# A change to a kernel

A Trainium2 kernel in Tile. Each change is traced through the code before it is run; then its result is given, and at the end why.

## The inputs

From the reference program:

~~~python
kernel_name = 'mk_adj_resnorm_d2_adj_512_022de6'
def setup_inputs(seed: int = 0):
    np.random.seed(seed)
    _w = jnp.asarray
    def _rec_inputs():
        import jax
        import jax.numpy as jnp
        _gk = jax.random.key(seed)
        x = -0.0002928 + 1 * jax.random.normal(jax.random.fold_in(_gk, 1), (32, 512, 512), jnp.float32)
        _w = (1.0 + jnp.arange(512, dtype=jnp.float32)) ** -0.5
        _w = _w / _w.mean()
        _pij = jnp.clip(0.03125 * _w[:, None] * _w[None, :], 0.0, 1.0)
        _a = jax.random.uniform(jax.random.fold_in(_gk, 2), (512, 512)) < _pij
        _a = jnp.logical_or(_a, jnp.eye(512, dtype=bool))
        _af = _a.astype(jnp.float32)
        adj = _af
        return x, adj
    x, adj = _rec_inputs()
    def _L0_gnn_setup():
        import jax, jax.numpy as jnp
        import numpy as np
        B, N, D = (4, 2048, 512)
        H, HD = (8, 64)
        key = jax.random.key(seed)
        ks = jax.random.split(key, 6)
        x = jax.random.normal(ks[0], (B, N, D), dtype=jnp.float32)
        adj = (jax.random.uniform(ks[1], (N, N)) < 0.1).astype(jnp.float32)
        adj = jnp.maximum(adj, jnp.eye(N, dtype=jnp.float32))
        s = 0.02
        Wq = jax.random.normal(ks[2], (D, H * HD), dtype=jnp.float32) * s
        Wk = jax.random.normal(ks[3], (D, H * HD), dtype=jnp.float32) * s
        Wv = jax.random.normal(ks[4], (D, H * HD), dtype=jnp.float32) * s
        bq = jnp.zeros((H * HD,), dtype=jnp.float32)
        bk = jnp.zeros((H * HD,), dtype=jnp.float32)
        bv = jnp.zeros((H * HD,), dtype=jnp.float32)
        return {'x': x, 'adj': adj, 'Wq': Wq, 'bq': bq, 'Wk': Wk, 'bk': bk, 'Wv': Wv, 'bv': bv}
    _L0_gnn_all = _L0_gnn_setup()
    _L0_gnn_in = {k: v for k, v in _L0_gnn_all.items() if k in ('Wq', 'bq', 'Wk', 'bk', 'Wv', 'bv', )}
    del _L0_gnn_all
    def _L1_gnn_setup():
        import jax, jax.numpy as jnp
        import numpy as np
        B, N, F_IN, F_OUT = (16, 2048, 512, 512)
        key = jax.random.key(seed)
        k1, k2, k3 = jax.random.split(key, 3)
        x = jax.random.normal(k1, (B, N, F_IN), dtype=jnp.float32)
        adj = jax.random.uniform(k2, (N, N), dtype=jnp.float32)
        bound = np.sqrt(6.0 / F_OUT)
        weight = jax.random.uniform(k3, (F_IN, F_OUT), dtype=jnp.float32, minval=-bound, maxval=bound)
        bias = jnp.zeros((F_OUT,), dtype=jnp.float32)
        return {'x': x, 'adj': adj, 'weight': weight, 'bias': bias}
    _L1_gnn_all = _L1_gnn_setup()
    _L1_gnn_in = {k: v for k, v in _L1_gnn_all.items() if k in ('weight', 'bias', )}
    del _L1_gnn_all
    return {
        "x": x,
        "adj": adj,
        "L0_gnn_Wq": _L0_gnn_in["Wq"],
        "L0_gnn_bq": _L0_gnn_in["bq"],
        "L0_gnn_Wk": _L0_gnn_in["Wk"],
        "L0_gnn_bk": _L0_gnn_in["bk"],
        "L0_gnn_Wv": _L0_gnn_in["Wv"],
        "L0_gnn_bv": _L0_gnn_in["bv"],
        "L1_gnn_weight": _L1_gnn_in["weight"],
        "L1_gnn_bias": _L1_gnn_in["bias"],
    }
~~~

## The kernel

This version passes the check below.

~~~python
from contextlib import ExitStack
import concourse.bass as bass
import concourse.tile as tile
from concourse import mybir
from concourse.bass import ts
from concourse.masks import make_identity
from concourse._compat import with_exitstack
F32 = mybir.dt.float32
I32 = mybir.dt.int32
F32R = mybir.dt.float32r
AF = mybir.ActivationFunctionType
ALU = mybir.AluOpType
AX = mybir.AxisListType
P = 128
H = 8
HD = 64
EPS = 1e-5
MASKED = -1e9
TINY = 1.1754943508222875e-38
CUT = 60.0
INV_LOW, INV_HIGH = 1e-25, 1e25
@with_exitstack
def unshifted(
    ctx: ExitStack,
    tc: tile.TileContext,
    x: bass.AP,
    adj: bass.AP,
    Wq: bass.AP,
    bq: bass.AP,
    Wk: bass.AP,
    bk: bass.AP,
    Wv: bass.AP,
    bv: bass.AP,
    W1: bass.AP,
    b1: bass.AP,
    out: bass.AP,
):
    nc = tc.nc
    B, N, D = x.shape
    NT = N // P
    DT = D // P
    G = H // 2
    SCALE = 1.0 / HD**0.5
    consts = ctx.enter_context(tc.tile_pool(name="consts", bufs=1))
    acts = ctx.enter_context(tc.tile_pool(name="acts", bufs=2))
    work = ctx.enter_context(tc.tile_pool(name="work", bufs=2))
    small = ctx.enter_context(tc.tile_pool(name="small", bufs=3))
    ps_mm = ctx.enter_context(tc.tile_pool(name="ps_mm", bufs=2, space=bass.MemoryType.PSUM))
    ps_sc = ctx.enter_context(tc.tile_pool(name="ps_sc", bufs=2, space=bass.MemoryType.PSUM))
    ps_sm = ctx.enter_context(tc.tile_pool(name="ps_sm", bufs=1, space=bass.MemoryType.PSUM))
    ps_av = ctx.enter_context(tc.tile_pool(name="ps_av", bufs=1, space=bass.MemoryType.PSUM))
    X = {}
    def load_x(b):
        X[b] = acts.tile([P, 16, DT, 32], F32, name="x", bufs=1)
        for q in range(4):
            nc.sync.dma_start(
                X[b][32 * q : 32 * (q + 1)],
                x[b][:, ts(q, P)].rearrange("(k s) (t r) -> s k t r", s=32, r=32),
            )
    XR = {}
    def load_residual(b):
        XR[b] = acts.tile([P, NT, D], F32, name="xr", bufs=1)
        nc.sync.dma_start(XR[b], x[b].rearrange("(t p) d -> p t d", p=P))
    def load_blocked(w, name, engine):
        t = consts.tile([P, DT, w.shape[1]], F32, name=name)
        for q in range(4):
            engine.dma_start(t[32 * q : 32 * (q + 1)], w[ts(q, P), :].rearrange("(t r) o -> r t o", r=32))
        return t
    def load_weight(w, name, pool=consts):
        t = pool.tile([P, DT, w.shape[1]], F32, name=name)
        nc.sync.dma_start(t, w.rearrange("(t p) o -> p t o", p=P))
        return t
    def load_row(v, name):
        t = consts.tile([P, v.shape[0]], F32, name=name)
        nc.sync.dma_start(t, bass.AP(tensor=v.tensor, offset=v.offset, ap=[[0, P], [1, v.shape[0]]]))
        return t
    def load_column(v, name):
        t = consts.tile([P, DT], F32, name=name)
        nc.sync.dma_start(t, v.rearrange("(t p) -> p t", p=P))
        return t
    load_x(0)
    wv = load_blocked(Wv, "wv", nc.scalar)
    bv_r = load_row(bv, "bv_r")
    bk_c = load_column(bk, "bk_c")
    bq_c = load_column(bq, "bq_c")
    wk = load_blocked(Wk, "wk", nc.sync)
    wq = load_blocked(Wq, "wq", nc.scalar)
    adj_sb = acts.tile([P, NT, N], F32, name="xr", bufs=1)
    nc.sync.dma_start(adj_sb, adj.rearrange("(t p) o -> p t o", p=P))
    w1 = load_weight(W1, "w1")
    b1_r = load_row(b1, "b1_r")
    if B > 1:
        load_x(1)
    ident = consts.tile([P, P], F32, name="ident")
    make_identity(nc, ident)
    minus_half = consts.tile([P, NT], F32, name="minus_half")
    nc.gpsimd.memset(minus_half, -0.5)
    sel = consts.tile([P, 2, 32], F32, name="sel")
    nc.gpsimd.memset(sel, 0.0)
    for c in range(2):
        nc.gpsimd.memset(sel[:, c, c : c + 1], 1.0)
    bq_s = consts.tile([P, DT], F32, name="bq_s")
    nc.vector.tensor_scalar(bq_s, bq_c, SCALE, None, op0=ALU.mult)
    INV = consts.tile([P, B, NT, H], F32, name="inv")
    maskT = consts.tile([P, NT, N], F32, name="maskT")
    adjT = consts.tile([P, NT, N], F32R, name="adjT")
    dis = consts.tile([P, NT], F32, name="dis")
    lost = consts.tile([P, NT], F32, name="lost")
    def adjacency():
        for m in range(NT):
            p = ps_mm.tile([P, N], F32, name="mm")
            for n in range(NT):
                nc.tensor.transpose(p[:, ts(n, P)], adj_sb[:, n, ts(m, P)], ident)
            nc.vector.tensor_scalar(maskT[:, m, :], p, 0.0, MASKED, op0=ALU.is_equal, op1=ALU.mult)
            nc.vector.tensor_copy(adjT[:, m, :], p)
            off = work.tile([P, N], F32, name="off", tag="e", bufs=3)
            nc.vector.tensor_tensor(off, p, adjT[:, m, :], ALU.not_equal)
            nc.vector.tensor_reduce(lost[:, m : m + 1], off, AX.X, ALU.add)
        deg = consts.tile([P, NT], F32, name="deg")
        nc.vector.tensor_reduce(deg, adj_sb, AX.X, ALU.add)
        pos = consts.tile([P, NT], F32, name="pos")
        nc.vector.tensor_scalar(pos, deg, 0.0, None, op0=ALU.is_gt)
        safe = consts.tile([P, NT], F32, name="safe")
        nc.vector.tensor_scalar(safe, deg, TINY, None, op0=ALU.max)
        root = consts.tile([P, NT], F32, name="root")
        nc.gpsimd.tensor_tensor(root, safe, minus_half, ALU.pow)
        nc.vector.tensor_mul(dis, root, pos)
    QT, KT, V = {}, {}, {}
    def project(b):
        xb = X[b]
        xT = acts.tile([P, DT, N], F32, name="xT", tag="T", bufs=2)
        def turn(d):
            nc.vector.transpose(xT[:, d, :].rearrange("p (k s) -> p k s", s=32), xb[:, :, d, :])
        def heads(w, bias, scale, to, name, o):
            to[b, o] = acts.tile([P, N], F32, name=name, bufs=5)
            p = ps_mm.tile([P, N], F32, name="mm")
            for d in range(DT):
                nc.tensor.matmul(p, w[:, d, ts(o, P)], xT[:, d, :], start=d == 0, stop=d == DT - 1)
            nc.scalar.activation(to[b, o], p, AF.Identity, bias=bias[:, o : o + 1], scale=scale)
        def value(n):
            if n == 0:
                V[b] = acts.tile([P, NT, D], F32, name="v")
            p = ps_mm.tile([P, D], F32, name="mm")
            for d in range(DT):
                nc.tensor.matmul(p, xT[:, d, ts(n, P)], wv[:, d, :], start=d == 0, stop=d == DT - 1)
            nc.vector.tensor_add(V[b][:, n, :], p, bv_r)
        pieces = [(0.01, turn, (d,)) for d in range(DT)]
        pieces += [(4, value, (n,)) for n in range(NT)]
        for o in range(DT):
            pieces.append((4, heads, (wk, bk_c, 1.0, KT, "kT", o)))
            pieces.append((4, heads, (wq, bq_s, SCALE, QT, "qT", o)))
        return pieces
    E, ACC, AV, SM, YT, X1, HI, LO = {}, {}, {}, {}, {}, {}, {}, {}
    def scores(s):
        b, g, jj = s
        E[s] = work.tile([P, 2, 2, N], F32, name="e", bufs=3)
        for l in range(2):
            j = 2 * jj + l
            e = E[s][:, l]
            p = ps_sc.tile([P, 2, N], F32, name="sc")
            for k in range(2):
                r = slice(k * HD, (k + 1) * HD)
                nc.tensor.matmul(p[:, k, :], KT[b, g][r, ts(j, P)], QT[b, g][r, :], start=True, stop=True)
            nc.vector.scalar_tensor_tensor(
                e, p, CUT, maskT[:, j, None, :].to_broadcast([P, 2, N]), op0=ALU.min, op1=ALU.add
            )
            nc.scalar.activation(e, e, AF.Exp)
        if jj == 0:
            ACC[b, g] = work.tile([P, 2, N], F32, name="acc", bufs=3)
            nc.gpsimd.tensor_add(ACC[b, g], E[s][:, 0], E[s][:, 1])
        else:
            for l in range(2):
                nc.gpsimd.tensor_add(ACC[b, g], ACC[b, g], E[s][:, l])
    def values(s):
        b, g, jj = s
        e = E.pop(s)
        if jj == 0:
            AV[b, g] = ps_av.tile([P, N], F32, name="av")
        av = AV[b, g]
        for l in range(2):
            j = 2 * jj + l
            for k in range(2):
                nc.tensor.matmul(
                    av[k * HD : (k + 1) * HD, :], V[b][:, j, ts(2 * g + k, HD)], e[:, l, k, :],
                    start=j == 0, stop=j == NT - 1,
                )
        if jj == 0:
            return
        yb = work.tile([P, 4, NT, 32], F32, name="yb", bufs=2)
        nc.vector.transpose(
            yb.rearrange("p l i s -> p i l s"), av.rearrange("p (i r l) -> p i l r", i=NT, l=4)
        )
        if g == 0:
            YT[b] = acts.tile([P, 2 * H, NT, 32], F32, name="yT", bufs=1)
        for q in range(4):
            nc.sync.dma_start(
                YT[b][:, 4 * g + q].rearrange("p i s -> p (i s)"),
                yb[32 * q : 32 * (q + 1)].rearrange("r l i s -> r l (i s)"),
            )
    def sums(b, c):
        if c == 0:
            SM[b] = ps_sm.tile([P, N], F32, name="sm")
        for q in range(4):
            nc.tensor.matmul(
                SM[b][32 * q : 32 * (q + 1), :], sel[:, c, :], ACC[b, 2 * c + q // 2][:, q % 2, :],
                start=c == 0, stop=c == 1,
            )
    def layer_norm(to, y):
        st = small.tile([P, 6], F32, name="st")
        nc.vector.bn_stats(st, y)
        mv = small.tile([P, 2], F32, name="mv")
        nc.vector.bn_aggr(mv, st)
        ve = small.tile([P, 1], F32, name="ve")
        nc.vector.tensor_scalar(ve, mv[:, 1:2], EPS, None, op0=ALU.add)
        rstd = small.tile([P, 1], F32, name="rstd")
        nc.gpsimd.tensor_tensor(rstd, ve, minus_half[:, 0:1], ALU.pow)
        nc.vector.tensor_scalar(to, y, mv[:, 0:1], rstd, op0=ALU.subtract, op1=ALU.mult)
    def finish(b):
        def inverse():
            sT = work.tile([P, N], F32, name="sT", bufs=1)
            nc.vector.tensor_scalar(sT, SM.pop(b), 1e-36, None, op0=ALU.max)
            p = ps_mm.tile([P, NT, 4, 32], F32, name="mm")
            for i in range(NT):
                nc.tensor.transpose(p[:, i].rearrange("p q r -> p (q r)"), sT[:, ts(i, P)], ident)
            for c in range(2):
                nc.vector.reciprocal(INV[:, b, :, 4 * c : 4 * (c + 1)], p[:, :, :, c])
        def norm(i):
            if i == 0:
                X1[b] = acts.tile([P, NT, D], F32, name="x1", bufs=1)
                HI[b] = acts.tile([P, NT, D], F32R, name="hi", bufs=1)
                LO[b] = acts.tile([P, NT, D], F32R, name="lo", bufs=1)
            y = work.tile([P, D], F32, name="y")
            nc.vector.tensor_mul(
                y.rearrange("p (h c s) -> p h c s", h=H, s=32),
                YT[b][:, :, i, :].rearrange("p (h c) s -> p h c s", h=H),
                INV[:, b, i, :, None, None].to_broadcast([P, H, 2, 32]),
            )
            nc.gpsimd.tensor_add(y, y, XR[b][:, i, :])
            x1 = X1[b][:, i, :]
            layer_norm(x1, y)
            d = dis[:, i : i + 1]
            nc.scalar.activation(HI[b][:, i, :], x1, AF.Copy, scale=d)
            nc.vector.scalar_tensor_tensor(LO[b][:, i, :], x1, d, HI[b][:, i, :], op0=ALU.mult, op1=ALU.subtract)
            nc.gpsimd.tensor_add(x1, x1, b1_r)
        return [(1, inverse, ())] + [(0.01, norm, (i,)) for i in range(NT)]
    def convolve(b):
        Z = {}
        def first(d):
            if d == 0:
                Z[0] = acts.tile([P, DT, N], F32, name="zT", tag="T", bufs=2)
            p = ps_mm.tile([P, N], F32, name="mm")
            for m in range(NT):
                nc.tensor.matmul(p, HI[b][:, m, ts(d, P)], adjT[:, m, :], start=m == 0, stop=False)
                nc.tensor.matmul(p, LO[b][:, m, ts(d, P)], adjT[:, m, :], start=False, stop=m == NT - 1)
            nc.scalar.copy(Z[0][:, d, :], p)
        def second(n):
            p = ps_mm.tile([P, D], F32, name="mm")
            for d in range(DT):
                nc.tensor.matmul(p, Z[0][:, d, ts(n, P)], w1[:, d, :], start=d == 0, stop=d == DT - 1)
            y = work.tile([P, D], F32, name="y")
            nc.vector.scalar_tensor_tensor(
                y, p, dis[:, n : n + 1], X1[b][:, n, :], op0=ALU.mult, op1=ALU.add
            )
            ob = work.tile([P, D], F32, name="ob")
            layer_norm(ob, y)
            nc.sync.dma_start(out[b, ts(n, P), :], ob)
        return [(2, first, (d,)) for d in range(DT)] + [(4, second, (n,)) for n in range(NT)]
    def run(pieces, share=1.0):
        due = share * sum(c for c, _, _ in pieces)
        done = 0
        while pieces and done < due:
            c, f, args = pieces.pop(0)
            f(*args)
            done += c
    steps = [(b, g, jj) for b in range(B) for g in range(G) for jj in range(2)]
    S = len(steps)
    PER = 2 * G
    run(project(0))
    adjacency()
    side = []
    for k in range(S + 2):
        b, at = divmod(k, PER)
        if at == 0 and b and b <= B:
            load_residual(b - 1)
        if at == 2:
            run(side)
            ahead = project(b + 1) if b + 1 < B else []
            early = DT + NT + 4
            side = ahead[:early]
            if b:
                side = finish(b - 1) + side + convolve(b - 1)
            side = side + ahead[early:]
            if b + 2 < B:
                load_x(b + 2)
        if k < S:
            scores(steps[k])
        if 1 <= k <= S:
            values(steps[k - 1])
        if k >= 2:
            pb, pg, pj = steps[k - 2]
            if pj == 1 and pg % 2:
                sums(pb, pg // 2)
        run(side, 1.0 / (PER - (at - 2) % PER))
    run(side)
    for f in (finish, convolve):
        run(f(B - 1))
    inv = INV.rearrange("p b i h -> p (b i h)")
    low = work.tile([P, B * NT * H], F32, name="low", tag="e", bufs=3)
    nc.vector.tensor_scalar(low, inv, INV_LOW, None, op0=ALU.is_gt)
    fine = work.tile([P, B * NT * H], F32, name="fine", tag="e", bufs=3)
    nc.vector.tensor_scalar(fine, inv, INV_HIGH, None, op0=ALU.is_lt)
    nc.vector.tensor_mul(fine, fine, low)
    count = small.tile([P, 1], F32, name="count")
    nc.vector.tensor_reduce(count, fine, AX.X, ALU.add)
    more = small.tile([P, 1], F32, name="more")
    nc.vector.tensor_reduce(more, lost, AX.X, ALU.add)
    nc.vector.tensor_sub(count, count, more)
    ones = small.tile([P, 1], F32, name="ones")
    nc.vector.memset(ones, 1.0)
    p = ps_mm.tile([1, 1], F32, name="mm")
    nc.tensor.matmul(p, count, ones, start=True, stop=True)
    bad = small.tile([1, 1], I32, name="bad")
    nc.vector.tensor_scalar(bad, p, -1.0, float(P * B * NT * H), op0=ALU.mult, op1=ALU.add)
    return nc.values_load(bad, min_val=0, max_val=P * B * NT * H + N * N)
@with_exitstack
def general(
    ctx: ExitStack,
    tc: tile.TileContext,
    x: bass.AP,
    adj: bass.AP,
    Wq: bass.AP,
    bq: bass.AP,
    Wk: bass.AP,
    bk: bass.AP,
    Wv: bass.AP,
    bv: bass.AP,
    W1: bass.AP,
    b1: bass.AP,
    out: bass.AP,
):
    nc = tc.nc
    B, N, D = x.shape
    NT = N // P
    DT = D // P
    SCALE = 1.0 / HD**0.5
    consts = ctx.enter_context(tc.tile_pool(name="consts", bufs=1))
    acts = ctx.enter_context(tc.tile_pool(name="acts", bufs=2))
    work = ctx.enter_context(tc.tile_pool(name="work", bufs=3))
    small = ctx.enter_context(tc.tile_pool(name="small", bufs=4))
    ps_mm = ctx.enter_context(tc.tile_pool(name="ps_mm", bufs=2, space=bass.MemoryType.PSUM))
    ps_sc = ctx.enter_context(tc.tile_pool(name="ps_sc", bufs=2, space=bass.MemoryType.PSUM))
    ps_tr = ctx.enter_context(tc.tile_pool(name="ps_tr", bufs=2, space=bass.MemoryType.PSUM))
    ps_av = ctx.enter_context(tc.tile_pool(name="ps_av", bufs=2, space=bass.MemoryType.PSUM))
    X = {}
    def load_x(b):
        X[b] = acts.tile([P, NT, D], F32, name="x")
        nc.sync.dma_start(X[b], x[b].rearrange("(t p) d -> p t d", p=P))
    def load_weight(w, name, pool=consts):
        t = pool.tile([P, DT, w.shape[1]], F32, name=name)
        nc.sync.dma_start(t, w.rearrange("(t p) o -> p t o", p=P))
        return t
    def load_row(v, name):
        t = consts.tile([P, v.shape[0]], F32, name=name)
        nc.sync.dma_start(t, bass.AP(tensor=v.tensor, offset=v.offset, ap=[[0, P], [1, v.shape[0]]]))
        return t
    def load_column(v, name):
        t = consts.tile([P, DT], F32, name=name)
        nc.sync.dma_start(t, v.rearrange("(t p) -> p t", p=P))
        return t
    load_x(0)
    wq = load_weight(Wq, "wq")
    wk = load_weight(Wk, "wk")
    bk_c = load_column(bk, "bk_c")
    bq_c = load_column(bq, "bq_c")
    wv = load_weight(Wv, "wv")
    bv_r = load_row(bv, "bv_r")
    adj_sb = load_weight(adj, "ob", acts)
    w1 = load_weight(W1, "w1")
    b1_r = load_row(b1, "b1_r")
    ident = consts.tile([P, P], F32, name="ident")
    make_identity(nc, ident)
    minus_half = consts.tile([P, NT], F32, name="minus_half")
    nc.gpsimd.memset(minus_half, -0.5)
    bq_s = consts.tile([P, DT], F32, name="bq_s")
    nc.vector.tensor_scalar(bq_s, bq_c, SCALE, None, op0=ALU.mult)
    mask = consts.tile([P, NT, N], F32, name="mask")
    nc.vector.tensor_scalar(mask, adj_sb, 0.0, MASKED, op0=ALU.is_equal, op1=ALU.mult)
    naT = consts.tile([P, NT, N], F32, name="naT")
    def norm_adj():
        deg = consts.tile([P, NT], F32, name="deg")
        nc.vector.tensor_reduce(deg, adj_sb, AX.X, ALU.add)
        pos = consts.tile([P, NT], F32, name="pos")
        nc.vector.tensor_scalar(pos, deg, 0.0, None, op0=ALU.is_gt)
        safe = consts.tile([P, NT], F32, name="safe")
        nc.vector.tensor_scalar(safe, deg, TINY, None, op0=ALU.max)
        root = consts.tile([P, NT], F32, name="root")
        nc.gpsimd.tensor_tensor(root, safe, minus_half, ALU.pow)
        dis = consts.tile([P, NT], F32, name="dis")
        nc.vector.tensor_mul(dis, root, pos)
        for n in range(NT):
            nc.vector.tensor_scalar(adj_sb[:, n, :], adj_sb[:, n, :], dis[:, n : n + 1], None, op0=ALU.mult)
        for m in range(NT):
            p = ps_mm.tile([P, N], F32, name="mm")
            for n in range(NT):
                nc.tensor.transpose(p[:, ts(n, P)], adj_sb[:, n, ts(m, P)], ident)
            nc.vector.tensor_scalar(naT[:, m, :], p, dis[:, m : m + 1], None, op0=ALU.mult)
    QT, KT, V = {}, {}, {}
    def project(b):
        xb = X[b]
        xT = acts.tile([P, DT, N], F32, name="xT", bufs=1)
        for d in range(DT):
            p = ps_mm.tile([P, N], F32, name="mm")
            for n in range(NT):
                nc.tensor.transpose(p[:, ts(n, P)], xb[:, n, ts(d, P)], ident)
            nc.scalar.copy(xT[:, d, :], p)
        QT[b] = acts.tile([P, DT, N], F32, name="qT")
        KT[b] = acts.tile([P, DT, N], F32, name="kT")
        V[b] = acts.tile([P, NT, D], F32, name="v")
        for w, bias, scale, to in ((wk, bk_c, 1.0, KT[b]), (wq, bq_s, SCALE, QT[b])):
            for o in range(DT):
                p = ps_mm.tile([P, N], F32, name="mm")
                for d in range(DT):
                    nc.tensor.matmul(p, w[:, d, ts(o, P)], xT[:, d, :], start=d == 0, stop=d == DT - 1)
                nc.scalar.activation(to[:, o, :], p, AF.Identity, bias=bias[:, o : o + 1], scale=scale)
        for n in range(NT):
            p = ps_mm.tile([P, D], F32, name="mm")
            for d in range(DT):
                nc.tensor.matmul(p, xT[:, d, ts(n, P)], wv[:, d, :], start=d == 0, stop=d == DT - 1)
            nc.vector.tensor_add(V[b][:, n, :], p, bv_r)
    E, ET, SUMS, AV, X1 = {}, {}, {}, {}, {}
    def scores(s):
        b, i, h = s
        r = slice((h % 2) * HD, (h % 2 + 1) * HD)
        p = ps_sc.tile([P, N], F32, name="sc")
        nc.tensor.matmul(p, QT[b][r, h // 2, ts(i, P)], KT[b][r, h // 2, :], start=True, stop=True)
        neg = work.tile([P, N], F32, name="neg")
        low = small.tile([P, 1], F32, name="low")
        nc.vector.tensor_tensor_reduce(
            neg, p, mask[:, i, :], scale=-1.0, scalar=3.4028234663852886e38, op0=ALU.add, op1=ALU.min, accum_out=low
        )
        if h == 0:
            SUMS[b, i] = small.tile([P, H], F32, name="sums")
        E[s] = work.tile([P, N], F32, name="e", bufs=4)
        nc.scalar.activation(
            E[s], neg, AF.Exp, bias=low, scale=-1.0, accum_out=SUMS[b, i][:, h : h + 1]
        )
    def turn(s):
        e = E.pop(s)
        p = ps_tr.tile([P, NT, P], F32, name="tr")
        for j in range(NT):
            nc.tensor.transpose(p[:, j, :], e[:, ts(j, P)], ident)
        ET[s] = work.tile([P, NT, P], F32, name="eT")
        if s[2] % 2:
            nc.vector.tensor_copy(ET[s], p)
        else:
            nc.scalar.copy(ET[s], p)
    def layer_norm(to, y):
        st = small.tile([P, 6], F32, name="st")
        nc.vector.bn_stats(st, y)
        mv = small.tile([P, 2], F32, name="mv")
        nc.vector.bn_aggr(mv, st)
        ve = small.tile([P, 1], F32, name="ve")
        nc.vector.tensor_scalar(ve, mv[:, 1:2], EPS, None, op0=ALU.add)
        rstd = small.tile([P, 1], F32, name="rstd")
        nc.gpsimd.tensor_tensor(rstd, ve, minus_half[:, 0:1], ALU.pow)
        nc.vector.tensor_scalar(to, y, mv[:, 0:1], rstd, op0=ALU.subtract, op1=ALU.mult)
    def values(s):
        b, i, h = s
        if h == 0:
            AV[b, i] = ps_av.tile([P, H, HD], F32, name="av")
        av = AV[b, i]
        et = ET.pop(s)
        for j in range(NT):
            nc.tensor.matmul(
                av[:, h, :], et[:, j, :], V[b][:, j, ts(h, HD)], start=j == 0, stop=j == NT - 1
            )
        if h < H - 1:
            return
        inv = small.tile([P, H], F32, name="inv")
        nc.vector.reciprocal(inv, SUMS.pop((b, i)))
        y = work.tile([P, D], F32, name="y")
        nc.vector.tensor_mul(
            y.rearrange("p (h d) -> p h d", h=H), av, inv[:, :, None].to_broadcast([P, H, HD])
        )
        nc.gpsimd.tensor_add(y, y, X[b][:, i, :])
        if i == 0:
            X1[b] = acts.tile([P, NT, D], F32, name="x1")
        layer_norm(X1[b][:, i, :], y)
    def convolve(b):
        x1 = X1.pop(b)
        zT = acts.tile([P, DT, N], F32, name="zT", bufs=1)
        for d in range(DT):
            p = ps_mm.tile([P, N], F32, name="mm")
            for m in range(NT):
                nc.tensor.matmul(p, x1[:, m, ts(d, P)], naT[:, m, :], start=m == 0, stop=m == NT - 1)
            nc.scalar.copy(zT[:, d, :], p)
        ob = acts.tile([P, NT, D], F32, name="ob")
        for n in range(NT):
            xb1 = work.tile([P, D], F32, name="xb1", bufs=2)
            nc.gpsimd.tensor_add(xb1, x1[:, n, :], b1_r)
            p = ps_mm.tile([P, D], F32, name="mm")
            for d in range(DT):
                nc.tensor.matmul(p, zT[:, d, ts(n, P)], w1[:, d, :], start=d == 0, stop=d == DT - 1)
            y = work.tile([P, D], F32, name="y")
            nc.vector.tensor_add(y, p, xb1)
            layer_norm(ob[:, n, :], y)
        nc.sync.dma_start(out[b].rearrange("(t p) d -> p t d", p=P), ob)
    steps = [(b, i, h) for b in range(B) for i in range(NT) for h in range(H)]
    S = len(steps)
    PER = NT * H
    project(0)
    norm_adj()
    for k in range(S + 3):
        if k < S:
            b, at = divmod(k, PER)
            if at == PER // 2 and b + 1 < B:
                project(b + 1)
            scores(steps[k])
        if 2 <= k < S + 2:
            turn(steps[k - 2])
        if k >= 3:
            values(steps[k - 3])
            b, at = divmod(k - 3, PER)
            if at == 0 and b + 1 < B:
                load_x(b + 1)
            if at == 8 and b:
                convolve(b - 1)
    convolve(B - 1)
def kernel_body(tc: tile.TileContext, *args: bass.AP):
    bad = unshifted(tc, *args)
    with tc.If(bad > 0):
        general(tc, *args)
_INS = [
    "x",
    "adj",
    "L0_gnn_Wq",
    "L0_gnn_bq",
    "L0_gnn_Wk",
    "L0_gnn_bk",
    "L0_gnn_Wv",
    "L0_gnn_bv",
    "L1_gnn_weight",
    "L1_gnn_bias",
]
_OUTS = [((32, 512, 512), "float32")]
def kernel(**inputs):
    import numpy as _np
    import concourse.bacc as _bacc
    import concourse.tile as _tile
    from concourse import mybir as _mybir
    from concourse.bass_utils import run_bass_kernel_spmd as _run
    nc = _bacc.Bacc("TRN2", target_bir_lowering=False, num_devices=1)
    arrays, args = {}, []
    for name in _INS:
        a = _np.ascontiguousarray(inputs[name])
        arrays[f"in_{name}_dram"] = a
        args.append(nc.dram_tensor(f"in_{name}_dram", a.shape, _mybir.dt.from_np(a.dtype), kind="ExternalInput").ap())
    for i, (shape, dtype) in enumerate(_OUTS):
        dt = _mybir.dt.from_np(_np.dtype(dtype))
        args.append(nc.dram_tensor(f"out_{i}_dram", shape, dt, kind="ExternalOutput").ap())
    with _tile.TileContext(nc) as tc:
        kernel_body(tc, *args)
    r = _run(nc, [arrays], core_ids=[0])
    got = tuple(r.results[0][f"out_{i}_dram"] for i in range(len(_OUTS)))
    return got[0]
~~~

## The check

Each version is built for the chip and then run in the instruction-level simulator with its race detector on. The run must end, and the outputs must be finite and agree with the reference within bounds. A version can fail by a data race, a semaphore race, a deadlock, NaN or inf, wrong values, a read of memory that it has not written, or a refusal by the build. The simulator fills memory that was never written with NaN and refuses most reads of bytes that still belong to an earlier tile. Tile gives a tile its slot at its first write; tiles of one tag take their slots in the order in which the code first writes them, while other ready work may be reordered; a deadlock over slots is found when the kernel is built. The race detector takes semaphore waits and drains, with what follows from them, as order. Queue order serves between TensorE's matmuls and transposes, except in the row-tile case below; on another engine it does not order a compute instruction's write after an earlier compute instruction's read, whatever the distance. It also counts as data races, when nothing orders them, two engines on one PSUM bank and 32-partition quadrant, reads included; two matmuls from different row tiles of one tiling mode into one bank and quadrant; and two Pool instructions in which different Q7 cores both read or both write the same 16 partitions, the cores being counted from each operand's start partition. A wait on an engine's compute instruction covers its earlier compute instructions. Most reads of SBUF or PSUM bytes last written under another tensor's name are refused, padding included.

## Change 1, to the kernel above

~~~diff
--- before.py
+++ after.py
@@ -59,7 +59,7 @@
             )
     XR = {}
     def load_residual(b):
-        XR[b] = acts.tile([P, NT, D], F32, name="xr", bufs=1)
+        XR[b] = acts.tile([P, NT, D], F32, name="xr", bufs=2)
         nc.sync.dma_start(XR[b], x[b].rearrange("(t p) d -> p t d", p=P))
     def load_blocked(w, name, engine):
         t = consts.tile([P, DT, w.shape[1]], F32, name=name)
@@ -85,7 +85,7 @@
     bq_c = load_column(bq, "bq_c")
     wk = load_blocked(Wk, "wk", nc.sync)
     wq = load_blocked(Wq, "wq", nc.scalar)
-    adj_sb = acts.tile([P, NT, N], F32, name="xr", bufs=1)
+    adj_sb = acts.tile([P, NT, N], F32, name="xr", bufs=2)
     nc.sync.dma_start(adj_sb, adj.rearrange("(t p) o -> p t o", p=P))
     w1 = load_weight(W1, "w1")
     b1_r = load_row(b1, "b1_r")
@@ -101,7 +101,7 @@
         nc.gpsimd.memset(sel[:, c, c : c + 1], 1.0)
     bq_s = consts.tile([P, DT], F32, name="bq_s")
     nc.vector.tensor_scalar(bq_s, bq_c, SCALE, None, op0=ALU.mult)
-    INV = consts.tile([P, B, NT, H], F32, name="inv")
+    FINE = consts.tile([P, B], F32, name="fine")
     maskT = consts.tile([P, NT, N], F32, name="maskT")
     adjT = consts.tile([P, NT, N], F32R, name="adjT")
     dis = consts.tile([P, NT], F32, name="dis")
@@ -144,13 +144,13 @@
             for d in range(DT):
                 nc.tensor.matmul(p, xT[:, d, ts(n, P)], wv[:, d, :], start=d == 0, stop=d == DT - 1)
             nc.vector.tensor_add(V[b][:, n, :], p, bv_r)
-        pieces = [(0.01, turn, (d,)) for d in range(DT)]
+        pieces = [(0, turn, (d,)) for d in range(DT)]
         pieces += [(4, value, (n,)) for n in range(NT)]
         for o in range(DT):
             pieces.append((4, heads, (wk, bk_c, 1.0, KT, "kT", o)))
             pieces.append((4, heads, (wq, bq_s, SCALE, QT, "qT", o)))
         return pieces
-    E, ACC, AV, SM, YT, X1, HI, LO = {}, {}, {}, {}, {}, {}, {}, {}
+    E, ACC, AV, SM, YT, HI, LO = {}, {}, {}, {}, {}, {}, {}
     def scores(s):
         b, g, jj = s
         E[s] = work.tile([P, 2, 2, N], F32, name="e", bufs=3)
@@ -205,46 +205,73 @@
                 SM[b][32 * q : 32 * (q + 1), :], sel[:, c, :], ACC[b, 2 * c + q // 2][:, q % 2, :],
                 start=c == 0, stop=c == 1,
             )
-    def layer_norm(to, y):
+    def statistics(y, mv, ve):
         st = small.tile([P, 6], F32, name="st")
         nc.vector.bn_stats(st, y)
-        mv = small.tile([P, 2], F32, name="mv")
         nc.vector.bn_aggr(mv, st)
-        ve = small.tile([P, 1], F32, name="ve")
         nc.vector.tensor_scalar(ve, mv[:, 1:2], EPS, None, op0=ALU.add)
-        rstd = small.tile([P, 1], F32, name="rstd")
-        nc.gpsimd.tensor_tensor(rstd, ve, minus_half[:, 0:1], ALU.pow)
-        nc.vector.tensor_scalar(to, y, mv[:, 0:1], rstd, op0=ALU.subtract, op1=ALU.mult)
+    def inverse_root(ve):
+        rstd = small.tile([P, ve.shape[1]], F32, name="rstd")
+        nc.gpsimd.tensor_tensor(rstd, ve, minus_half[:, : ve.shape[1]], ALU.pow)
+        return rstd
     def finish(b):
+        t = {}
         def inverse():
             sT = work.tile([P, N], F32, name="sT", bufs=1)
             nc.vector.tensor_scalar(sT, SM.pop(b), 1e-36, None, op0=ALU.max)
             p = ps_mm.tile([P, NT, 4, 32], F32, name="mm")
             for i in range(NT):
                 nc.tensor.transpose(p[:, i].rearrange("p q r -> p (q r)"), sT[:, ts(i, P)], ident)
+            t["inv"] = small.tile([P, NT, H], F32, name="inv")
             for c in range(2):
-                nc.vector.reciprocal(INV[:, b, :, 4 * c : 4 * (c + 1)], p[:, :, :, c])
-        def norm(i):
-            if i == 0:
-                X1[b] = acts.tile([P, NT, D], F32, name="x1", bufs=1)
-                HI[b] = acts.tile([P, NT, D], F32R, name="hi", bufs=1)
-                LO[b] = acts.tile([P, NT, D], F32R, name="lo", bufs=1)
+                nc.vector.reciprocal(t["inv"][:, :, 4 * c : 4 * (c + 1)], p[:, :, :, c])
+        def judge():
+            inv = t["inv"].rearrange("p i h -> p (i h)")
+            low = small.tile([P, NT * H], F32, name="low")
+            nc.vector.tensor_scalar(low, inv, INV_LOW, None, op0=ALU.is_gt)
+            nc.vector.scalar_tensor_tensor(low, inv, INV_HIGH, low, op0=ALU.is_lt, op1=ALU.mult)
+            nc.vector.tensor_reduce(FINE[:, b : b + 1], low, AX.X, ALU.add)
+        def add(i):
             y = work.tile([P, D], F32, name="y")
             nc.vector.tensor_mul(
                 y.rearrange("p (h c s) -> p h c s", h=H, s=32),
                 YT[b][:, :, i, :].rearrange("p (h c) s -> p h c s", h=H),
-                INV[:, b, i, :, None, None].to_broadcast([P, H, 2, 32]),
-            )
-            nc.gpsimd.tensor_add(y, y, XR[b][:, i, :])
-            x1 = X1[b][:, i, :]
-            layer_norm(x1, y)
+                t["inv"][:, i, :, None, None].to_broadcast([P, H, 2, 32]),
+            )
+            nc.gpsimd.tensor_add(XR[b][:, i, :], y, XR[b][:, i, :])
+        def measure(i):
+            if i == 0:
+                t["mv"] = small.tile([P, NT, 2], F32, name="mv1")
+                t["ve"] = small.tile([P, NT], F32, name="ve1")
+            statistics(XR[b][:, i, :], t["mv"][:, i, :], t["ve"][:, i : i + 1])
+        def root():
+            t["rstd"] = inverse_root(t["ve"])
+        def norm(i):
+            if i == 0:
+                HI[b] = acts.tile([P, NT, D], F32R, name="hi", bufs=1)
+                LO[b] = acts.tile([P, NT, D], F32R, name="lo", bufs=1)
+            x1 = XR[b][:, i, :]
+            nc.vector.tensor_scalar(
+                x1, x1, t["mv"][:, i, 0:1], t["rstd"][:, i : i + 1], op0=ALU.subtract, op1=ALU.mult
+            )
             d = dis[:, i : i + 1]
             nc.scalar.activation(HI[b][:, i, :], x1, AF.Copy, scale=d)
             nc.vector.scalar_tensor_tensor(LO[b][:, i, :], x1, d, HI[b][:, i, :], op0=ALU.mult, op1=ALU.subtract)
             nc.gpsimd.tensor_add(x1, x1, b1_r)
-        return [(1, inverse, ())] + [(0.01, norm, (i,)) for i in range(NT)]
+        order = [(1, inverse, ()), (0, add, (0,)), (0, add, (1,)), (0, measure, (0,)), (0, add, (2,))]
+        order += [(0, measure, (1,)), (0, add, (3,)), (0, measure, (2,)), (0, measure, (3,)), (0, root, ())]
+        order += [(0, judge, ())] + [(0, norm, (i,)) for i in range(NT)]
+        return order
+    def weave(side, main):
+        out, done = [], 0
+        for k, piece in enumerate(main):
+            due = len(side) * (k + 1) // len(main)
+            out += side[done:due] + [piece]
+            done = due
+        return out + side[done:]
     def convolve(b):
         Z = {}
+        Y = {}
         def first(d):
             if d == 0:
                 Z[0] = acts.tile([P, DT, N], F32, name="zT", tag="T", bufs=2)
@@ -257,18 +284,28 @@
             p = ps_mm.tile([P, D], F32, name="mm")
             for d in range(DT):
                 nc.tensor.matmul(p, Z[0][:, d, ts(n, P)], w1[:, d, :], start=d == 0, stop=d == DT - 1)
-            y = work.tile([P, D], F32, name="y")
+            y = work.tile([P, D], F32, name="ob", bufs=3)
             nc.vector.scalar_tensor_tensor(
-                y, p, dis[:, n : n + 1], X1[b][:, n, :], op0=ALU.mult, op1=ALU.add
-            )
-            ob = work.tile([P, D], F32, name="ob")
-            layer_norm(ob, y)
-            nc.sync.dma_start(out[b, ts(n, P), :], ob)
-        return [(2, first, (d,)) for d in range(DT)] + [(4, second, (n,)) for n in range(NT)]
+                y, p, dis[:, n : n + 1], XR[b][:, n, :], op0=ALU.mult, op1=ALU.add
+            )
+            mv = small.tile([P, 2], F32, name="mv")
+            ve = small.tile([P, 1], F32, name="ve")
+            statistics(y, mv, ve)
+            Y[n] = y, mv, inverse_root(ve)
+        def store(n):
+            y, mv, rstd = Y.pop(n)
+            nc.vector.tensor_scalar(y, y, mv[:, 0:1], rstd, op0=ALU.subtract, op1=ALU.mult)
+            nc.sync.dma_start(out[b, ts(n, P), :], y)
+        pieces = [(2, first, (d,)) for d in range(DT)]
+        for n in range(NT):
+            pieces.append((4, second, (n,)))
+            if n:
+                pieces.append((0, store, (n - 1,)))
+        return pieces + [(0, store, (NT - 1,))]
     def run(pieces, share=1.0):
         due = share * sum(c for c, _, _ in pieces)
         done = 0
-        while pieces and done < due:
+        while pieces and (done < due or share == 1.0):
             c, f, args = pieces.pop(0)
             f(*args)
             done += c
@@ -277,18 +314,20 @@
     PER = 2 * G
     run(project(0))
     adjacency()
-    side = []
+    side, late = [], []
     for k in range(S + 2):
         b, at = divmod(k, PER)
-        if at == 0 and b and b <= B:
-            load_residual(b - 1)
         if at == 2:
             run(side)
             ahead = project(b + 1) if b + 1 < B else []
             early = DT + NT + 4
             side = ahead[:early]
             if b:
-                side = finish(b - 1) + side + convolve(b - 1)
+                chain = finish(b - 1)
+                if b < B - 1:
+                    side = chain[:1] + weave(chain[1:], side) + convolve(b - 1)
+                else:
+                    side, late = chain, convolve(b - 1)
             side = side + ahead[early:]
             if b + 2 < B:
                 load_x(b + 2)
@@ -301,17 +340,13 @@
             if pj == 1 and pg % 2:
                 sums(pb, pg // 2)
         run(side, 1.0 / (PER - (at - 2) % PER))
+        if at == 1 and b:
+            load_residual(b - 1)
     run(side)
-    for f in (finish, convolve):
-        run(f(B - 1))
-    inv = INV.rearrange("p b i h -> p (b i h)")
-    low = work.tile([P, B * NT * H], F32, name="low", tag="e", bufs=3)
-    nc.vector.tensor_scalar(low, inv, INV_LOW, None, op0=ALU.is_gt)
-    fine = work.tile([P, B * NT * H], F32, name="fine", tag="e", bufs=3)
-    nc.vector.tensor_scalar(fine, inv, INV_HIGH, None, op0=ALU.is_lt)
-    nc.vector.tensor_mul(fine, fine, low)
+    run(weave(finish(B - 1), late))
+    run(convolve(B - 1))
     count = small.tile([P, 1], F32, name="count")
-    nc.vector.tensor_reduce(count, fine, AX.X, ALU.add)
+    nc.vector.tensor_reduce(count, FINE, AX.X, ALU.add)
     more = small.tile([P, 1], F32, name="more")
     nc.vector.tensor_reduce(more, lost, AX.X, ALU.add)
     nc.vector.tensor_sub(count, count, more)
~~~

### Trace

1. The hunks in order.
 - `load_residual` and `adj_sb`: tag `xr` goes from 1 to 2 slots of 8192 bytes.
 - `INV` (4096 bytes) goes and `FINE` [P,32] comes in `consts`.
 - `project`: the turns cost 0. `X1` is dropped.
 - `layer_norm` splits into `statistics` and `inverse_root`. `finish` becomes inverse/add/measure/root/judge/norm, with `inv`, `low`, `mv1`, `ve1` in `small` (3 slots). The sum and the norm live in `XR[b]`. `weave` is new.
 - `second` uses tag `ob` with 3 slots, and `store` is separate and in place.
 - `run` drains everything at share 1.0.
 - The main loop weaves the chain, keeps `late` for batch 30, and calls `load_residual` at `at == 1` after `run`.
 - The tail weaves `finish(31)` with `late` and reduces `FINE`.

2. Space. `xr` adds 8192 and `x1` removes 8192. `ob` adds 2048. `consts` loses 4096 and gains 128. `small` gains 3 × (128+128+32+16) = 912 bytes, plus 3 × 12 for a wider `rstd`. Padding to 32 bytes does not change the sign: the total falls by about 1 KiB. The passing total fitted, so there is no refusal for space.

3. `xr` rotation. `adj_sb` takes slot 0, `XR[0]` slot 1 (k=9), `XR[1]` slot 0, `XR[2]` slot 1. Does `XR[b-1]` ever claim a slot with later readers? At k=8b+1 it takes the slot of `XR[b-3]`. The readers of `XR[b-3]` end with `second(3)` of `convolve(b-3)`, queued in block b-2 and drained at k=8(b-1)+1, since there `1.0 / (PER - (at - 2) % PER)` is 1/(8-7) = 1.0. For the last, `XR[31]` is loaded at k=257 (S+2 = 258, so k reaches 257, b=32, at=1) into the slot of `XR[29]`, whose convolution was drained at k=249. `XR[30]` keeps the other slot for `late`. Closed.

4. Every reader of `XR` has its load first: `finish(0)` is queued at k=10 and `XR[0]` loaded at k=9; `finish(31)` comes after the loop and its load is at k=257.

5. Middle block weave. `chain[1:]` has 14 pieces and `ahead[:12]` is 4 turns, 4 values, 4 heads. `due` runs 1,2,3,4,5,7,8,9,10,11,12,14: add0 turn0, add1 turn1, measure0 turn2, add2 turn3, measure1 value0, add3 measure2 value1, measure3 value2, root value3, judge, norm0, norm1, norm2 and norm3. Each producer precedes its consumer. Convolution follows entirely, so `HI[b]` is written before `first` reads it.

6. Costs. Total 1+16+16+8+16+16 = 73, an eighth is 9.1. The first run reaches inverse, value0, value1, value2 (13), so all four adds are issued. Six runs reach about 55, beyond the 33 of the early part, so K and Q of groups 0 and 1 and V exist before `scores` of the next batch. The remaining heads come by at=1, before group 2 at at=4. Closed by the share of 1.0 at at=1.

7. Block 31. `side` is `finish(30)` only, total cost 1. At k=250 due is 0.125, inverse runs, done=1. From k=251 to 256 the sum is 0, so `done < due` is false and nothing runs. At k=257 `share == 1.0` runs the other 14. The added clause is what prevents their loss.

8. That delay raises a question about `yT`, `bufs=1`. `YT[31]` is first written by the DMA in `values(steps[249])` at k=250, while the adds that read `YT[30]` are written at k=257. Is there a cycle? `YT[31]` waits for the four adds of batch 30. Behind it, `yb` (2 slots) stops at group 2, then `av` (1 slot) at group 3. The adds need `inv` of batch 30 (inverse at k=250, whose SM was completed at k=249), `XR[30]` (k=249), `YT[30]`, and tag `y`, which only `add` uses. None stands behind `YT[31]`, `yb`, `av`, `e` or `sc` in a tag's order. The graph has no cycle, and other ready work may be scheduled ahead. The passing code also writes `YT[b]` before the readers of `YT[b-1]` in each block, though only by part of one step. Here the adds must move ahead by seven steps; the printed lines show no limit on that.

9. Measure, root and norm of batch 30: `st`, `mv1`, `ve1` and `rstd` predecessors belong to batch 29, finished at k=249. `HI[30]` needs the readers of `HI[29]`, drained at k=249. Closed.

10. Final weave: side 15, main 12. Main is four firsts, second0, second1, store0, second2, store1, second3, store2, store3. `due` is 1,2,3,5,6,7,8,10,11,12,13,15. norm0 is index 11, emitted before second3, after all firsts (k=0..3). So `HI[31]` and `LO[31]` in their single slots come after every read of `HI[30]` and `LO[30]`. Had a norm preceded first3, a cycle would arise between the slot and the in-order `mm` tiles' work; it does not.

11. `rstd` in that weave: second0, second1, root, second2, second3. second2 takes second0's slot, read last by store0, already emitted. second3 takes second1's, read by store1, emitted. By convolve(31)'s second0 the readers of root's (the norms), of second2's (store2) and of second3's (store3) are all emitted. `mv`, `ve` and `ob` have at most two alive of three.

12. Tag `T`: ..., xT31, zT29, zT30, zT31. zT30 and zT31 take the two slots of zT29 and xT31, whose last readers (second3 and the last heads) ran by k=249. Closed.

13. Operands. `nc.gpsimd.tensor_add(XR[b][:, i, :], y, XR[b][:, i, :])` is SBUF only, each element in place and each Q7 core on its own partitions. The VectorE normalisation has two [P,1] fp32 scalars, the same dtype, as the Trainium skill's VectorE page requires ("Scalar operands"). `minus_half[:, : ve.shape[1]]` is [P,4] or [P,1], within its NT=4 columns. `judge` computes (inv < HIGH) * low, in place on `low`. All SBUF operands start at partition 0.

14. Values. After `norm`, x1 is read by HI, then by LO, then gets `b1_r`; the dependencies through `XR[b]` keep the add after both reads, since Tile tracks write-after-read. `second` reads x1 + b1. Same arithmetic as before. In `store` the DMA reads `y` after the in-place VectorE write.

15. The flag. `judge` runs for all 32 batches, filling columns 0..31 of `FINE`; the reduce gives 1024 per partition, and 128 × 1024 = 131072 equals `P * B * NT * H`. `lost` is untouched. No stale column is read, and `general` keeps its own pools.

16. Weighing. No race, unwritten read or space fault was found. The riskiest access is the write of `YT[31]` into the single `yT` slot seven steps before the code's reads of `YT[30]`. It closes because `add` depends only on `inv`, `XR[30]`, `YT[30]` and its own tag `y`. The forecast is a pass, with a build-time deadlock as the remaining risk.

Verdict before the run: it passes the check (chance of passing: 84 in 100).

### Result

The version passed the check.

## Why change 1 passed

A near version deadlocked:

~~~text
DeadlockException: Deadlock detected!
Tile xr_13969 (needed by I-13970, InstDMACopy from kernel.py::63) is waiting for a slot of tag 'xr' (without tag= or offset=, a tile's tag is its name) of pool 'acts' (bufs=1); all of that tag's slots are held by xr_13760.
Tile y_14024 (needed by I-14025, InstTensorTensor from kernel.py::236) is waiting for a slot of tag 'y' (without tag= or offset=, a tile's tag is its name) of pool 'work' (bufs=2); all of that tag's slots are held by y_13992, y_14005.
[cut]
~~~

From that version to this one:

~~~diff
--- before.py
+++ after.py
@@ -60,5 +60,5 @@
     XR = {}
     def load_residual(b):
-        XR[b] = acts.tile([P, NT, D], F32, name="xr", bufs=1)
+        XR[b] = acts.tile([P, NT, D], F32, name="xr", bufs=2)
         nc.sync.dma_start(XR[b], x[b].rearrange("(t p) d -> p t d", p=P))
     def load_blocked(w, name, engine):
@@ -86,5 +86,5 @@
     wk = load_blocked(Wk, "wk", nc.sync)
     wq = load_blocked(Wq, "wq", nc.scalar)
-    adj_sb = acts.tile([P, NT, N], F32, name="xr", bufs=1)
+    adj_sb = acts.tile([P, NT, N], F32, name="xr", bufs=2)
     nc.sync.dma_start(adj_sb, adj.rearrange("(t p) o -> p t o", p=P))
     w1 = load_weight(W1, "w1")
~~~

The place most likely to break is the hand-over from batch 30 to 31. `load_residual(31)` is written at k=257, before `run(weave(finish(B - 1), late))`, and `late` is `convolve(30)`, whose `second` still reads `XR[30]`. `bufs=2` on both `xr` calls gives `XR[31]` the slot of `XR[29]`, whose last reader was written by k=249.

The near version has `bufs=1`. Its message shows an `xr` load waiting on the one slot, and a third `y` waiting behind two held ones. Likely these are `XR[31]` waiting on `XR[30]`, and `add(2)` of batch 31 behind `add(0)` and `add(1)`, whose Pool adds need `XR[31]`.

A cycle follows from the code. The weave puts `measure(0)` and `measure(1)` of batch 31 before `second(0)` of batch 30. Tag `st` is first written in code order, so the statistics of `second(0)` wait for `XR[31]`. `store(0)` then cannot free its `ob` slot, and `second(3)`, the fourth user of three `ob` slots, cannot read `XR[30]`. The slot is never freed. The cut message does not show the `st` and `ob` links.

The rule is the stated one: tiles of one tag are first written in code order. Earlier batches drain the old convolution before the next load.

On a chip. No chip run of this version is shown, and a pass in the simulator leaves that open.

The trace in hindsight. The forecast was right. Step 3 decided it: "`XR[30]` keeps the other slot for `late`", with `XR[29]` drained at k=249; both recount correctly. It did not trace what one slot would cause through `st` and `ob`, and step 16 ranked `yT` as riskier than the `xr` hand-over.

Step 6's "Six runs reach about 55" is low: the pieces done are 13, 12, 8, 8, 8 and 8, which is 57. The conclusion stands, since 33 was enough.

Step 8 rested partly on a guess about how far the adds can move ahead of code order ("the printed lines show no limit on that"). The pass settles that doubt for `YT[31]`, and it agrees with the space count of step 2 and the weave orders of steps 10 and 11.

Step 10's aside that a norm before `first3` would make a cycle is not supported. `norm` takes no `mm` tile, so nothing printed makes `first3` wait for it, and by step 8's own reasoning the reads of `HI[30]` could move ahead.

To carry over. When a change delays one batch's last readers past the next batch's load, count the slots of the shared tile at that hand-over. Then follow the other tags that the interleaved pieces share, in code order, to see whether the late readers can still run.
